# A change to a kernel

A Trainium2 kernel in raw Bass. Each change is traced through the code before it is run; then its result is given, and at the end why.

## The inputs

The reference program's inputs, by name, type and shape:

~~~text
L0_attn_x: float32 [2, 1024, 512]
L0_attn_ln_gamma: float32 [512]
L0_attn_ln_beta: float32 [512]
L0_attn_W_in: float32 [512, 8]
L0_attn_b_in: float32 [8]
L0_attn_decay_logit: float32 [8]
L0_attn_W_out: float32 [8, 512]
L0_attn_b_out: float32 [512]
L0_attn_D_skip: float32 [512]
L0_attn_W_down: float32 [512, 8]
L0_attn_b_down: float32 [8]
L0_attn_W_up: float32 [8, 512]
L0_attn_b_up: float32 [512]
L0_ffn_W1: float32 [2048, 512]
L0_ffn_W2: float32 [512, 2048]
L0_ffn_W3: float32 [2048, 512]
L1_attn_W_qkv: float32 [1536, 512]
L1_attn_b_qkv: float32 [1536]
L1_attn_W_out: float32 [512, 512]
L1_attn_b_out: float32 [512]
L1_ffn_w_gate: float32 [512, 2048]
L1_ffn_w_up: float32 [512, 2048]
L1_ffn_w_down: float32 [2048, 512]
~~~

## The kernel

This version passes the check below. Parts that the changes do not touch are left out, as marked.

~~~python
from contextlib import ExitStack
from dataclasses import dataclass
import concourse.bass as bass
from concourse import mybir
F32 = mybir.dt.float32
F32R = mybir.dt.float32r
BF16 = mybir.dt.bfloat16
ALU = mybir.AluOpType
ACT = mybir.ActivationFunctionType
AX_X = mybir.AxisListType.X
P = 128
B, S, D = 2, 1024, 512
T = B * S
NT = T // P
KD = D // P
# ... lines 16 to 18 left out
W = 512
TT = T // W
HEADS, E = 16, 32
VC = 2 * E + 1
EPS = 1e-5
def alloc(nc, ctx):
    sems = []
    def sb(name, shape, dt=F32):
        return ctx.enter_context(nc.sbuf_tensor(name, shape, dt))
    def ps(name, shape, dt=F32):
        return ctx.enter_context(nc.psum_tensor(name, shape, dt))
    def sem(name):
        sems.append(nc.alloc_semaphore(name))
        return sems[-1]
    ctx.callback(lambda: sems and nc.clear_and_free_semaphores(sems))
    return sb, ps, sem
def phase(nc, program, *args):
    program(nc, *args)
    nc.all_engine_barrier()
class Tally:
    def __init__(self, sem):
        self.sem, self.n = sem, 0
# ... lines 41 to 56 left out
def layer_zero(nc, t, ident, x_hi, x_lo, spare, half_turned, parked, raw_at, ahead):
# ... lines 58 to 64 left out
    Q = NT // QUARTERS
# ... lines 66 to 69 left out
    with ExitStack() as ctx:
        sb, ps, named = alloc(nc, ctx)
        def sem(name):
            return named("z_" + name)
# ... lines 74 to 80 left out
        at = nc.sbuf_base
# ... lines 82 to 98 left out
        stack = nc.alloc_sbuf_tensor_at("state_stack", [P, W], F32R, offset=late + 16 * D)
# ... lines 100 to 118 left out
        both = sb("both", [P, 2 * R])
# ... lines 120 to 124 left out
        rest = sb("rest", [P, NT, R])
# ... lines 126 to 140 left out
        turned, x_round, x_split = sem("turned"), sem("x_round"), sem("x_split")
# ... lines 142 to 159 left out
        block = ctx.enter_context(nc.Block())
# ... lines 161 to 341 left out
        def _(pe):
            def turn(q, k, bank):
                if k == 0:
                    pe.wait_ge(n1_done, Q * q + Q)
                for j in range(J):
                    mm = pe.transpose(bank[:, j * P:(j + 1) * P], n1[q][:, j, k * P:(k + 1) * P], ident[:, :])
                mm.then_inc(turned, 1)
# ... lines 349 to 402 left out
            def turn_wide():
                pe.wait_ge(low_kept, QUARTERS)
                for k in range(KD):
                    mm = pe.transpose(p_side[0:R + 1, 1, k * P:(k + 1) * P], wide_t[:, k, 0:R + 1], ident[:, :])
                mm.then_inc(setup_done, 1)
            def hidden(u, c, j):
# ... lines 409 to 417 left out
                for k in range(KD):
                    pe.matmul(acc[:, c % 2], gu_hi[:, c, j, k], x_hi[:, t, k], start=(k == 0), stop=False)
                    pe.matmul(acc[:, c % 2], gu_hi[:, c, j, k], x_lo[:, t, k], start=False, stop=False)
                    mm = pe.matmul(acc[:, c % 2], gu_lo[:, c, j, k], x_hi[:, t, k], start=False, stop=(k == KD - 1))
                mm.then_inc(done, 1)
            def output(u, j):
# ... lines 424 to 429 left out
                for c in range(NC):
                    pe.matmul(p_out[:, j % 2], h_hi[:, u % 2, c, rows], d_hi[:, c], start=(c == 0), stop=False)
                    pe.matmul(p_out[:, j % 2], h_hi[:, u % 2, c, rows], d_lo[:, c], start=False, stop=False)
                    mm = pe.matmul(p_out[:, j % 2], h_lo[:, u % 2, c, rows], d_hi[:, c], start=False, stop=(c == NC - 1))
                mm.then_inc(out_done, 1)
            def turn_u(q):
# ... lines 436 to 441 left out
                for j in range(J):
                    mm = pe.transpose(p_side[0:R + 1, 0, j * P:(j + 1) * P], u_tok[:, Q * q + j], ident[:, :])
                mm.then_inc(u_turned, 1)
            def widen(q, j):
                if j == 0:
                    pe.wait_ge(s_split, q + 1)
                    for i in range(J):
                        mm = pe.matmul(p_side[:, 0, R * i:R * i + R], stack[0:64 + R + 1, i * P:(i + 1) * P],
# ... lines 450 to 461 left out
            def turn_hf(q):
                pe.wait_ge(hf_done, q + 1)
                pe.wait_ge(x2_done, Q * q + 3)
                for j in range(J):
                    mm = pe.transpose(p_side[0:R + 1, 1, j * P:(j + 1) * P], hf[:, j], ident[:, :])
# ... lines 467 to 535 left out
            def turn_last(q, k, bank):
# ... lines 537 to 546 left out
                for j in range(J):
                    mm = pe.transpose(bank[:, j * P:(j + 1) * P], res[:, Q * q + j, k * P:(k + 1) * P], ident[:, :])
                mm.then_inc(turned, 1)
            def project(m):
# ... lines 551 to 555 left out
                for k in range(KD):
                    pe.matmul(ahead.bank[:, m], ahead.hi[:, i, k], x_hi[:, q, k], start=(k == 0), stop=False)
                    pe.matmul(ahead.bank[:, m], ahead.hi[:, i, k], x_lo[:, q, k], start=False, stop=False)
                    mm = pe.matmul(ahead.bank[:, m], ahead.lo[:, i, k], x_hi[:, q, k], start=False, stop=(k == KD - 1))
# ... lines 560 to 590 left out
        def _(act):
# ... lines 592 to 755 left out
        def _(dve):
# ... lines 757 to 817 left out
            def row(o, n):
# ... lines 819 to 882 left out
            def stack_hf_rest(q):
                dve.wait_ge(hf_round, 2 * q + 2)
                dve.tensor_tensor(stack[64:64 + R + 1], p_side[0:R + 1, 1], stack[0:R + 1].bitcast(F32),
                                  ALU.subtract).then_inc(hf_split, 1)
            def add_up(i):
# ... lines 888 to 890 left out
                dve.tensor_tensor(res[:, i], res[:, i], p_side[:, i % 2], ALU.add).then_inc(up_added, 1)
            def product(u, c):
# ... lines 893 to 895 left out
                dve.tensor_tensor(h, h, p_up[:, c % 2], ALU.mult).then_inc(hid_done, 1)
            def lo(u, c):
                dve.wait_ge(hi_done, NC * u + c + 1)
                dve.tensor_tensor(h_lo[:, u % 2, c], hid[:, u % 2, c], h_hi[:, u % 2, c].bitcast(F32),
                                  ALU.subtract).then_inc(lo_done, 1)
            def add(u, j):
# ... lines 902 to 909 left out
                dve.tensor_tensor(r, r, p_out[:, j % 2], ALU.add).then_inc(added, 1)
# ... lines 911 to 922 left out
            for u in range(UNITS):
# ... lines 924 to 980 left out
                for j in range(J):
                    if u >= 1:
                        add(u - 1, j)
# ... lines 984 to 993 left out
            last_moments(2)
            rsqrt(11, quarter(2), mean_neg)
            for j in range(J):
                add(UNITS - 1, j)
                dve.wait_ge(added, J * (UNITS - 1) + j + 1)
                dve.bn_stats(stats[:, 3 * Q + j], res[:, 3 * Q + j]).then_inc(step.up(), 1)
            aggregate(3)
            add_eps(quarter(3))
# ... lines 1002 to 1017 stand in the diff
    QUADS = HEADS // 4
    QK = 2 * B * 2
    BANKS = 4
    with ExitStack() as ctx:
        sb, ps, sem = alloc(nc, ctx)
        raw_w, w_hi, w_lo = ahead.raw, ahead.hi, ahead.lo
        raw_v = sb("raw_v", [P, KD, D])
        v_hi = sb("v_hi", [P, KD, D], F32R)
        v_lo = sb("v_lo", [P, KD, D], F32R)
        bias, scale, consts = ahead.bias, ahead.scale, ahead.consts
        pair_bias = sb("pair_bias", [P, 2])
        one = sb("one", [P, 1])
        val = sb("val", [P, 2, W])
        qk = [sb("qk0", [P, 2, S], F32R), qk_parts]
        v = sb("v_out", [P, BANKS, QUADS, 4, VC], F32R)
        p_job = ahead.bank
        p_v = ps("p_v", [P, BANKS, D])
        one_set, scale_done = sem("one_set"), sem("scale_done")
        w_loaded, w_rounded, w_split, job_done = ahead.loaded, ahead.rounded, ahead.split, ahead.done
        w_biased = [sem(f"w_biased{i}") for i in range(2)]
        job_used = sem("job_used")
        qk_rounded, qk_split, v_rounded, v_split = sem("qk_rounded"), sem("qk_split"), sem("v_rounded"), sem("v_split")
        mask_f = sb("mask_f", [P, 2, P])
        mask_loaded, first_loaded = sem("mask_loaded"), sem("first_loaded")
        v_stored = [sem(f"v_stored{i}") for i in range(BANKS)]
        wv_loaded, wv_rounded, wv_split, v_done = sem("wv_loaded"), sem("wv_rounded"), sem("wv_split"), sem("v_done")
        block = ctx.enter_context(nc.Block())
        @block.sync
        def _(sp):
            def load_w(quad, i, first=False):
                if not first:
                    sp.wait_ge(w_split[i], quad)
                sp.dma_start(raw_w[:, i], wqk[quad, i]).then_inc(w_loaded[i], 16)
            def body(it, last):
                if not last:
                    for i in range(2):
                        load_w(it + 1, i)
                for n in range(4):
                    sp.wait_ge(qk_split, QK * it + 2 * n + 2)
                    sp.dma_start(qk_dram[4 * it + n].rearrange("h p n -> p h n"), qk[n % 2][:].bitcast(F32))\
                        .then_inc(qk_stored[n % 2], 16)
            for k in range(KD):
                sp.dma_start(raw_v[:, k], wv[:, k]).then_inc(wv_loaded, 16)
            body(0, False)
            for m in range(NT):
                if m == 0:
                    sp.wait_ge(one_set, 2)
                sp.wait_ge(v_split, m + 1)
                b, tb = divmod(m, S // P)
                to = v_dram.rearrange("(q b) p n -> b p q n", b=B)[b, :, :, tb * 4 * VC:(tb + 1) * 4 * VC]
                sp.dma_start(to, v[:, m % BANKS].rearrange("p q h c -> p q (h c)").bitcast(F32))\
                    .then_inc(v_stored[m % BANKS], 16)
# ... lines 1070 to 1076 stand in the diff
            for b in range(B):
                load_values(sp, v_first, v_dram, 0, b, first_loaded)
            with sp.Fori(1, QUADS - 1) as it:
                body(it, False)
            body(QUADS - 1, True)
            sp.wait_ge(qk_stored[0], 16 * 2 * QUADS)
            sp.wait_ge(first_loaded, 2 * STACKS + 16 * B)
        @block.gpsimd
        def _(pool):
            def split_w(quad, i, first=False):
                pool.wait_ge(w_loaded[i], 16 * (quad + 1))
                if not first:
                    pool.wait_ge(job_done, QK * (quad - 1) + 2 * i + 6)
                pool.tensor_tensor(w_hi[:, i].rearrange("p k m -> p (k m)"), raw_w[:, i].rearrange("p k m -> p (k m)"),
                                   one[:, :].to_broadcast([P, D]), ALU.mult).then_inc(w_rounded[i], 1)
                pool.wait_ge(w_rounded[i], quad + 1)
                pool.tensor_tensor(w_lo[:, i], raw_w[:, i], w_hi[:, i].bitcast(F32), ALU.subtract).then_inc(w_split[i], 1)
            pool.memset(one[:], 1.0).then_inc(one_set, 1)
            pool.memset(v[:, :, :, :, 2 * E:].bitcast(F32), 1.0).then_inc(one_set, 1)
            pool.wait_ge(one_set, 2)
            for k in range(KD):
                pool.wait_ge(wv_loaded, 16 * KD)
# ... lines 1099 to 1104 stand in the diff
        @block.tensor
        def _(pe):
            def body(it, first):
                for m in range(BANKS if first else 0, QK):
                    i, t = m // 2 % 2, 2 * (m // 4) + m % 2
                    if m in (0, 2):
                        pe.wait_ge(w_split[i], it + 1)
                    pe.wait_ge(job_used, QK * it + m + 1 - BANKS)
                    for k in range(KD):
                        for y, (w, x) in enumerate(((w_hi, x_hi), (w_hi, x_lo), (w_lo, x_hi))):
                            mm = pe.matmul(p_job[:, m % BANKS], w[:, i, k], x[:, t, k], start=(k + y == 0),
                                           stop=(k == KD - 1 and y == 2))
                    mm.then_inc(job_done, 1)
            body(0, True)
            pe.wait_ge(wv_split, KD)
            for m in range(NT):
                if m >= BANKS:
                    pe.wait_ge(v_split, m + 1 - BANKS)
                for k in range(KD):
                    for y, (w, x) in enumerate(((v_hi, x_hi), (v_hi, x_lo), (v_lo, x_hi))):
                        mm = pe.matmul(p_v[:, m % BANKS], x[:, m // 4, k, m % 4 * P:(m % 4 + 1) * P], w[:, k], start=(k + y == 0),
                                       stop=(k == KD - 1 and y == 2))
                mm.then_inc(v_done, 1)
            with pe.Fori(1, QUADS) as it:
                body(it, False)
        @block.scalar
        def _(act):
            def body(it, first):
                for m in range(QK):
                    i = m // 2 % 2
                    act.wait_ge(job_done, QK * it + m + 1)
                    if m in (0, 2):
                        act.wait_ge(w_biased[i], it + 1)
                    if not (first and m < 2):
                        act.wait_ge(qk_split, QK * it + m - 1)
                    act.activation(val[:, m % 2], p_job[:, m % BANKS], ACT.Identity, bias=pair_bias[:, i:i + 1],
                                   scale=scale[:, 0:1]).then_inc(job_used, 1)
            act.wait_ge(consts, 32)
            body(0, True)
            for m in range(NT):
                act.wait_ge(v_done, m + 1)
                if m >= BANKS:
                    act.wait_ge(v_stored[m % BANKS], 16 * (m // BANKS))
                act.activation(v[:, m % BANKS, :, :, 0:E], p_v[:, m % BANKS].rearrange("p (q h e) -> p q h e", q=QUADS, h=4),
                               ACT.Copy).then_inc(v_rounded, 1)
            with act.Fori(1, QUADS) as it:
                body(it, False)
        @block.vector
        def _(dve):
            def body(it, first):
                for m in range(QK):
                    if m in (0, 2):
                        i = m // 2
                        if not first:
                            dve.wait_ge(job_used, QK * (it - 1) + m + 6)
                        dve.tensor_copy(pair_bias[:, i:i + 1], bias[:, bass.ds(2 * it + i, 1)]).then_inc(w_biased[i], 1)
                    part = m % 2
                    dve.wait_ge(job_used, QK * it + m + 1)
                    if part == 0 and not (first and m < 4):
                        dve.wait_ge(qk_stored[m // 2 % 2], 16 * (2 * it + m // 4))
                    hi, lo = (qk[m // 2 % 2][:, half, part * W:(part + 1) * W] for half in range(2))
                    dve.tensor_copy(hi, val[:, m % 2]).then_inc(qk_rounded, 1)
                    dve.wait_ge(qk_rounded, QK * it + m + 1)
                    dve.tensor_tensor(lo, val[:, m % 2], hi.bitcast(F32), ALU.subtract).then_inc(qk_split, 1)
            dve.wait_ge(consts, 32)
            dve.tensor_scalar(bias[:], bias[:], scale[:, 0:1], None, ALU.mult).then_inc(scale_done, 1)
            dve.wait_ge(scale_done, 1)
            body(0, True)
            for m in range(NT):
                dve.wait_ge(v_rounded, m + 1)
                dve.tensor_tensor(v[:, m % BANKS, :, :, E:2 * E], p_v[:, m % BANKS].rearrange("p (q h e) -> p q h e", q=QUADS, h=4),
                                  v[:, m % BANKS, :, :, 0:E].bitcast(F32), ALU.subtract).then_inc(v_split, 1)
            dve.wait_ge(mask_loaded, 16)
# ... lines 1178 to 1184 stand in the diff
    HB = B * 4
# ... lines 1186 to 1224 stand in the diff
            if count > 0:
# ... lines 1226 to 1353 stand in the diff
def layer_end(nc, t, x_at, x_hi, x_lo, raw, raw_in, o_stored, o_dram, sum_dram, inv_dram, parked, out):
    UNITS = TT * NG
    J = W // P
    QUADS = HEADS // 4
    FLAT = KD * P
    with ExitStack() as ctx:
        sb, ps, named = alloc(nc, ctx)
        def sem(name):
            return named("e_" + name)
# ... lines 1363 to 1367 left out
        at = nc.sbuf_base
        sb("e_hid_slab", [P, 2 * NC * W])
        hid = nc.alloc_sbuf_tensor_at("e_hid", [P, 2, NC, W], F32, offset=at)
        h_lo = nc.alloc_sbuf_tensor_at("e_h_lo", [P, 2, NC, W], F32R, offset=at)
# ... lines 1372 to 1374 left out
        top = sb("top", [P, 2, W])
        less = sb("less", [P, 2, W])
        first = sb("first", [P, 2, W], BF16)
        both = sb("both2", [P, 2, W], BF16)
        vote = sb("vote", [P, 2, W], BF16)
        bias = sb("v_bias_sb", [P, QUADS])
        b_row = sb("bo_row", [P, D])
        inv_t = sb("inv_t", [P, HEADS * T // P])
        size = 4 * KD * W
        place = [(x_at + q * size, x_at + (TT + q) * size) for q in range(TT)]
        wo_hi, wo_lo = (nc.alloc_sbuf_tensor_at(n, [P, QUADS, D], F32R, offset=place[0][i]) for i, n in enumerate(("wo_hi", "wo_lo")))
        place = place[1:] + [(gu_at, gu_at + size)]
        o_sum, o_half = ([nc.alloc_sbuf_tensor_at(f"{n}{q}", [P, QUADS, W], F32, offset=place[q][i]) for q in range(TT)]
# ... lines 1388 to 1397 left out
        stored = [sem(f"stored{q}") for q in range(TT)]
# ... lines 1399 to 1404 left out
        block = ctx.enter_context(nc.Block())
# ... lines 1406 to 1411 left out
        LAST = [("unit", u) for u in range(UNITS - 1)] + [("rows", 0), ("unit", UNITS - 1)] + [("rows", q) for q in range(1, TT)]
# ... lines 1413 to 1420 left out
        def _(sp):
# ... lines 1422 to 1438 left out
            def load_inv(n):
                q, quad = divmod(n, QUADS)
# ... lines 1441 to 1447 left out
            def load_o(q):
                sp.wait_ge(up_done, free_after(q))
                for half, to in enumerate((o_sum[q], o_half[q])):
                    sp.dma_start(to[:], o_dram[:, half, :, q * W:(q + 1) * W].rearrange("q p t -> p q t")).then_inc(o_in[q], 16)
            def store(q):
                for j in range(0, J, 2):
                    a = slice(J * q + j, J * q + j + 2)
                    sp.wait_ge(added, J * turn_of["rows", q] + j + 2)
                    sp.dma_start(rows[:, a], res[:, a]).then_inc(stored[q], 16)
            sp.dma_start(bias[:], t["v_bias"]).then_inc(const_in, 16)
# ... lines 1458 to 1462 left out
            for semaphore in o_stored:
                sp.wait_ge(semaphore, 32 * (2 * HEADS * B // len(o_stored)))
            sp.dma_start(inv_t[:], sum_dram.rearrange(flat, k=2)).then_inc(sums_in, 16)
# ... lines 1466 to 1489 left out
        def _(pool):
            step = Tally(pool_step)
            def split(k, hi, lo):
# ... lines 1493 to 1528 left out
        def _(pe):
            def hidden(u, c):
                n, g, x = NC * u + c, u // TT, u % TT
                for j, (acc, done) in enumerate(((p_gate, gate_done), (p_up, up_done))):
# ... lines 1533 to 1536 left out
                    for k in range(KD):
                        pe.matmul(acc[:, c % 2], gu_hi[:, c, j, k], x_hi[:, x, k], start=(k == 0), stop=False)
                        pe.matmul(acc[:, c % 2], gu_hi[:, c, j, k], x_lo[:, x, k], start=False, stop=False)
                        mm = pe.matmul(acc[:, c % 2], gu_lo[:, c, j, k], x_hi[:, x, k], start=False, stop=(k == KD - 1))
                    mm.then_inc(done, 1)
            def output(n, j):
                what, u = LAST[n]
# ... lines 1544 to 1559 left out
                for c in range(NC):
                    pe.matmul(bank(n, j), hi[:, c, rows], w_hi[:, c], start=(c == 0), stop=False)
                    pe.matmul(bank(n, j), hi[:, c, rows], w_lo[:, c], start=False, stop=False)
                    mm = pe.matmul(bank(n, j), lo[:, c, rows], w_hi[:, c], start=False, stop=(c == NC - 1))
# ... lines 1564 to 1574 left out
        def _(act):
            def silu(u, c):
                n = NC * u + c
                act.wait_ge(gate_done, n + 1)
                if u >= 2:
                    act.wait_ge(out_done, J * (u - 1))
                act.activation(hid[:, u % 2, c], p_gate[:, c % 2], ACT.Silu).then_inc(silu_done, 1)
                act.wait_ge(hid_done, n + 1)
                if n >= 2:
                    act.wait_ge(compared, 3 * (n // 2))
                act.activation(mag[:, c % 2], hid[:, u % 2, c], ACT.Abs).then_inc(mag_done, 1)
            def round_rows(q, quad):
                act.wait_ge(divided, QUADS * q + quad + 1)
                act.activation(o_hi[q][:, quad], o_sum[q][:, quad], ACT.Identity,
                               bias=bias[:, quad:quad + 1]).then_inc(o_round, 1)
            for u in range(UNITS):
                for c in range(1 if u == 1 else 0, NC):
                    silu(u, c)
                    if u == UNITS - 1:
                        if c == 0:
                            act.wait_ge(const_in, 32)
                        round_rows(0, c)
                if u == 0:
                    silu(1, 0)
                for c in range(NC):
                    act.wait_ge(kept, NC * u + c + 1)
                    act.activation(h_hi[:, u % 2, c], hid[:, u % 2, c], ACT.Copy).then_inc(hi_done, 1)
            for q in range(1, TT):
                for quad in range(QUADS):
                    round_rows(q, quad)
        @block.vector
        def _(dve):
# ... lines 1607 to 1613 left out
            def choose(u):
# ... lines 1615 to 1625 left out
                dve.tensor_tensor(first[:, 0], first[:, 0], lead, ALU.subtract).then_inc(step.up(), 1)
                dve.tensor_tensor(first[:, 1], first[:, 1], lead, ALU.add).then_inc(step.up(), 1)
                dve.wait_ge(step.sem, step.n)
                for c, (votes, op, bound) in enumerate(((vote[:, 0], ALU.is_ge, 1.0), (first[:, 0], ALU.is_le, 0.0),
                                                        (vote[:, 1], ALU.is_ge, 1.0), (first[:, 1], ALU.is_le, 0.0))):
                    dve.scalar_tensor_tensor(hid[:, s, c], votes, bound, hid[:, s, c], op, ALU.mult).then_inc(kept, 1)
            def product(u, c):
# ... lines 1633 to 1635 left out
                dve.tensor_tensor(hid[:, s, c], hid[:, s, c], p_up[:, c % 2], ALU.mult).then_inc(hid_done, 1)
            def keep_low(u):
                s = u % 2
                for c in range(NC):
                    dve.wait_ge(hi_done, NC * u + c + 1)
                    dve.tensor_tensor(h_lo[:, s, c], hid[:, s, c], h_hi[:, s, c].bitcast(F32),
                                      ALU.subtract).then_inc(lo_done, 1)
            def add(n):
                what, u = LAST[n]
                for j in range(J):
# ... lines 1646 to 1651 left out
                    dve.tensor_tensor(res[:, i], res[:, i], bank(n, j), ALU.add).then_inc(added, 1)
            def divide(q, quad):
                n = QUADS * q + quad
                dve.wait_ge(inv_in[n % RING], 16 * 4 * (n // RING + 1))
                dve.wait_ge(summed, n + 1)
                dve.tensor_tensor(o_sum[q][:, quad], o_sum[q][:, quad], raw[:, n % RING], ALU.mult).then_inc(divided, 1)
            def keep_rest(q, quad):
                dve.wait_ge(o_round, QUADS * q + quad + 1)
                dve.scalar_tensor_tensor(o_lo[q][:, quad], o_sum[q][:, quad], bias[:, quad:quad + 1],
                                         o_hi[q][:, quad].bitcast(F32), ALU.add, ALU.subtract).then_inc(o_split, 1)
# ... lines 1662 to 1695 left out
def two_layers(nc, t, out):
    half_turned = nc.dram_tensor("w2_half_turned", [HID // P, P, D], F32, kind="Internal").ap()
    parked = nc.dram_tensor("res_parked", [T, D], F32, kind="Internal").ap()
    qk_dram = nc.dram_tensor("qk_parked", [HEADS // 2 * B, 2, P, S], F32, kind="Internal").ap()
    v_dram = nc.dram_tensor("v_parked", [HEADS // 4 * B, P, 4 * S // P * VC], F32, kind="Internal").ap()
    o_dram = nc.dram_tensor("o_parked", [HEADS // 4, 2, P, T], F32, kind="Internal").ap()
    sum_dram = nc.dram_tensor("sum_parked", [HEADS, 4, W], F32, kind="Internal").ap()
    inv_dram = nc.dram_tensor("inv_parked", [HEADS, 4, W], F32, kind="Internal").ap()
    with ExitStack() as ctx:
        sb, _, _ = alloc(nc, ctx)
        ident = sb("ident", [P, P])
        at = nc.sbuf_base
        x_hi = sb("x_hi", [P, TT, KD, W], F32R)
        x_lo = sb("x_lo", [P, TT, KD, W], F32R)
        spare = [at + 4 * KD * (T - W), at + 4 * KD * (2 * T - W)]
        handed = alloc(nc, ctx)[2]
        qk_bias, qk_scale = sb("qk_bias", [P, HEADS // 2]), sb("qk_scale", [P, 56])
        raw0_at = nc.sbuf_base
        sb("raw0_slab", [P, 3 * KD * P])
        w_at = nc.sbuf_base + 4 * (KD * P + KD * W + 8 * S)
        early = ctx.enter_context(ExitStack())
        ahead = Ahead(nc.alloc_sbuf_tensor_at("raw_w", [P, 2, KD, P], F32, offset=raw0_at),
# ... lines 1718 to 1722 left out
        phase(nc, layer_zero, t, ident, x_hi, x_lo, spare, half_turned, parked, raw0_at, ahead)
# ... lines 1724 to 1726 left out
        o_stored = [handed(f"o_stored{i}") for i in range(4)]
# ... lines 1728 to 1731 left out
        with ExitStack() as middle:
            sb1 = alloc(nc, middle)[0]
            o_at = nc.sbuf_base
            o_both = sb1("o_both", [VC, len(o_stored), W])
            qk_parts = nc.alloc_sbuf_tensor_at("qk1", [P, 2, S], F32R, offset=o_at)
            stack = sb1("stack", [P, 2, 2, 2, S], F32R)
            assert nc.sbuf_base == w_at
            sb1("w_slab", [P, 4 * KD * P])
            v = sb1("v", [P, B, S // P, 4, VC], F32R)
            mask = sb1("mask", [P, 2, P], BF16)
# ... lines 1742 to 1748 stand in the diff
    import numpy as np
    a = {n: np.asarray(v) for n, v in inputs.items()}
    l0 = {n[8:]: v for n, v in a.items() if n.startswith("L0_attn_")}
    f32 = np.float32
    def by_chunk(w):
        return w.reshape(KD, P, -1).transpose(1, 0, 2).reshape(P, -1)
    def in_order(w):
        return w.reshape(KD, P, 8, 16, 16).transpose(3, 1, 0, 4, 2).reshape(NG, NC, P, KD, P)
# ... lines 1757 to 1759 left out
    while hadamard.shape[0] < P:
        hadamard = np.block([[hadamard, hadamard], [hadamard, -hadamard]])
    turns = np.stack([hadamard, np.kron(hadamard[:16, :16], np.eye(8, dtype=f32))], 1)
    w_qkv, b_qkv = a["L1_attn_W_qkv"], a["L1_attn_b_qkv"]
    quads = HEADS // 4
    qk = w_qkv.T.reshape(KD, P, 3, quads, 2, 2 * E)[:, :, :2].transpose(3, 4, 1, 0, 2, 5)
    v = w_qkv.T.reshape(KD, P, 3, D)[:, :, 2].transpose(1, 0, 2)
    qk_scale = np.ones((P, 1), f32)
    qk_scale[:2 * E] = f32(1) / np.sqrt(f32(E))
# ... lines 1769 to 1806 left out
~~~

## The check

Each version is built for the chip and then run in the instruction-level simulator with its race detector on. The run must end, and the outputs must be finite and agree with the reference within bounds. A version can fail by a data race, a semaphore race, a deadlock, NaN or inf, wrong values, a read of memory that it has not written, or a refusal by the build. The simulator fills memory that was never written with NaN and refuses most reads of bytes that still belong to an earlier tile.

## Change 1, to the kernel above

~~~diff
--- before.py
+++ after.py
@@ -1002,16 +1002,15 @@
             rsqrt(12, quarter(3), mean_neg)
             x_rest(2, 1)
             x_rest(3, 1)
-STACKS = 16 * 16
-def load_stack(sp, stack, qk_dram, it, n, stacked):
-    here = qk_dram[4 * it + n]
+STACKS = 16 * 12
+def load_stack(sp, slot, qk_dram, pair, stacked):
     for a in range(2):
         for what in range(2):
             r = 2 * E * what + E * a
-            for block in range(4):
+            for block in range(3):
                 half = block // 2 if what == 0 else block % 2
-                sp.dma_start(stack[E * block:E * block + E, n % 2, a, what].bitcast(F32),
-                             here[half, r:r + E, :]).then_inc(stacked, 16)
+                sp.dma_start(slot[E * block:E * block + E, a, what].bitcast(F32),
+                             qk_dram[pair][half, r:r + E, :]).then_inc(stacked, 16)
 def load_values(sp, v, v_dram, quad, b, loaded):
     sp.dma_start(v[:, b].rearrange("p t a c -> p (t a c)").bitcast(F32), v_dram[B * quad + b]).then_inc(loaded, 16)
 def project_qkv(nc, wqk, wv, masks, x_hi, x_lo, qk_dram, v_dram, stack, v_first, mask, ahead, qk_parts, qk_stored):
@@ -1070,7 +1069,7 @@
                 if m in (5, 11):
                     for i in range(2):
                         sp.wait_ge(qk_stored[i], 32)
-                    load_stack(sp, stack, qk_dram, 0, m // 6, first_loaded)
+                    load_stack(sp, stack[:, m // 6], qk_dram, m // 6, first_loaded)
             sp.dma_start(mask_f[:], masks).then_inc(mask_loaded, 16)
             for i in range(BANKS):
                 sp.wait_ge(v_stored[i], 16 * NT // BANKS)
@@ -1099,6 +1098,8 @@
                 pool.tensor_scalar(v_hi[:, k], raw_v[:, k], 1.0, 0.0, ALU.mult, ALU.add).then_inc(wv_rounded, 1)
                 pool.wait_ge(wv_rounded, k + 1)
                 pool.tensor_tensor(v_lo[:, k], raw_v[:, k], v_hi[:, k].bitcast(F32), ALU.subtract).then_inc(wv_split, 1)
+            for n in range(2):
+                pool.memset(stack[3 * E:3 * E + 1, n, :, 1].bitcast(F32), 1.0)
             with pool.Fori(1, QUADS) as quad:
                 for i in range(2):
                     split_w(quad, i)
@@ -1178,7 +1179,7 @@
             dve.tensor_copy(mask[:], mask_f[:])
             with dve.Fori(1, QUADS) as it:
                 body(it, False)
-def attention(nc, mask, stack, v, ident, qk_dram, v_dram, o_dram, sum_dram, o_both, o_stored, qk_last, load_next):
+def attention(nc, mask, stack, v, qk_dram, v_dram, o_dram, sum_dram, o_both, o_stored, qk_last, load_next):
     G = 2
     QB = 4
     QUADS = HEADS // 4
@@ -1186,39 +1187,46 @@
     ROWS = QB * G
     BL = 12
     TB = 3
+    PB = 5
     PT = 6
+    K3 = 3 * E
     OS = len(o_stored)
-    AHEAD, BEHIND = 2, 1
+    AHEAD = 2
+    OWN = (1, 4, 6, 8)
     ORDER = {
-        "tensor": [("weigh", 10, -1), ("weigh", 11, -1), ("turn", 3, 0), ("score", 1, 1), ("turn", 4, 0),
-                   ("score", 2, 1), ("turn", 5, 0), ("weigh", 0, 0), ("turn", 6, 0), ("weigh", 1, 0),
-                   ("score", 3, 1), ("turn", 7, 0), ("turn", 8, 0), ("score", 4, 1), ("weigh", 2, 0),
-                   ("weigh", 3, 0), ("turn", 9, 0), ("score", 5, 1), ("turn", 10, 0), ("weigh", 4, 0),
-                   ("weigh", 5, 0), ("score", 6, 1), ("turn", 11, 0), ("weigh", 6, 0), ("turn", 0, 1),
-                   ("score", 7, 1), ("weigh", 7, 0), ("turn", 1, 1), ("turn", 2, 1), ("weigh", 8, 0),
-                   ("score", 0, 2), ("weigh", 9, 0)],
-        "scalar": [("round", 2, 0), ("exp", 0, 1), ("round", 3, 0), ("read_o", 1, -1), ("round", 4, 0),
-                   ("round", 5, 0), ("exp", 1, 1), ("exp", 2, 1), ("round", 6, 0), ("round", 7, 0),
-                   ("exp", 3, 1), ("round", 8, 0), ("read_o", 0, 0), ("exp", 4, 1), ("round", 9, 0),
-                   ("exp", 5, 1), ("round", 10, 0), ("round", 11, 0), ("round", 0, 1), ("exp", 6, 1),
-                   ("round", 1, 1), ("exp", 7, 1)],
-        "vector": [("rest", 1, 0), ("top", 0, 1), ("rest", 2, 0), ("rest", 3, 0), ("top", 1, 1),
-                   ("top", 2, 1), ("rest", 4, 0), ("rest", 5, 0), ("top", 3, 1), ("rest", 6, 0),
-                   ("rest", 7, 0), ("top", 4, 1), ("rest", 8, 0), ("top", 5, 1), ("rest", 9, 0),
-                   ("top", 6, 1), ("rest", 10, 0), ("rest", 11, 0), ("top", 7, 1), ("rest", 0, 1)],
+        "tensor": [("weigh", 0, 0), ("weigh", 1, 0), ("score", 5, 1), ("weigh", 2, 0), ("weigh", 3, 0), ("turned", 6, 0),
+                   ("score", 6, 1), ("turned", 7, 0), ("turned", 8, 0), ("weigh", 4, 0), ("weigh", 5, 0), ("score", 7, 1),
+                   ("score", 0, 2), ("turned", 9, 0), ("turned", 10, 0), ("turned", 11, 0), ("weigh", 6, 0),
+                   ("weigh", 7, 0), ("turned", 0, 1), ("score", 1, 2), ("score", 2, 2), ("turned", 1, 1),
+                   ("turned", 2, 1), ("weigh", 8, 0), ("weigh", 9, 0), ("score", 3, 2), ("weigh", 10, 0),
+                   ("weigh", 11, 0), ("score", 4, 2), ("turned", 3, 1), ("turned", 4, 1), ("turned", 5, 1)],
+        "scalar": [("exp", 3, 0), ("exp", 4, 0), ("round", 3, 0), ("exp", 5, 0), ("round", 5, 0), ("read_o", 0, 0),
+                   ("exp", 6, 0), ("exp", 7, 0), ("exp", 8, 0), ("round", 7, 0), ("exp", 9, 0), ("exp", 10, 0),
+                   ("round", 9, 0), ("exp", 11, 0), ("round", 10, 0), ("round", 11, 0), ("exp", 0, 1),
+                   ("round", 0, 1), ("exp", 1, 1), ("exp", 2, 1), ("round", 2, 1), ("read_o", 1, 0)],
+        "vector": [("top", 4, 1), ("rest", 2, 0), ("rest", 3, 0), ("top", 5, 1), ("rest", 5, 0), ("top", 6, 1),
+                   ("rest", 7, 0), ("top", 7, 1), ("top", 0, 2), ("rest", 9, 0), ("top", 1, 2), ("top", 2, 2),
+                   ("rest", 10, 0), ("rest", 11, 0), ("rest", 0, 1), ("top", 3, 2)],
+        "gpsimd": [("divide", 4, 0), ("divide", 6, 0), ("divide", 8, 0), ("divide", 1, 1)],
+        "sync": [("stack", 2, 0), ("store", 0, 0), ("values", 0, 0), ("place", 1, 1), ("place", 0, 2), ("store", 1, 0)],
     }
     with ExitStack() as ctx:
         sb, ps, sem = alloc(nc, ctx)
-        prob = sb("prob", [P, 2, ROWS * (ROWS + 1) // 2 * P])
-        top = sb("row_top", [P, ROWS])
+        third = sb("stack_third", [P, 2, 2, S], F32R)
+        prob = sb("prob", [P, PB, W])
+        top = sb("row_top", [P, 2, ROWS], F32R)
         pt_hi = sb("pt_hi", [P, PT, W], F32R)
         pt_lo = sb("pt_lo", [P, PT, W], F32R)
         p_score = ps("p_score", [P, 2, S])
         p_turn = ps("p_turn", [P, TB, W])
         p_o = ps("p_o", [P, W])
-        stacked = [sem(f"stacked{i}") for i in range(2)]
-        scored, topped, exped = sem("scored"), sem("topped"), sem("exped")
-        turned, rounded, split, weighted = sem("turned"), sem("rounded"), sem("split"), sem("weighted")
+        slots = [stack[:, 0], stack[:, 1], third[:]]
+        stacked = [sem(f"stacked{i}") for i in range(3)]
+        scored, topped, turned, exped = sem("scored"), sem("topped"), sem("turned"), sem("exped")
+        placed = [sem(f"placed{g}") for g in range(G)]
+        rounded, split, weighted = sem("rounded"), sem("split"), sem("weighted")
+        own_rounded, own_split = sem("own_rounded"), sem("own_split")
+        ones_set = sem("ones_set")
         o_read = sem("o_read")
         v_loaded = [sem(f"v_loaded{b}") for b in range(B)]
         def wait(engine, semaphore, count):
@@ -1226,128 +1234,153 @@
                 engine.wait_ge(semaphore, count)
         def width_of(r):
             return (r + 1) * P
-        def row_at(h, r, c0, c1):
-            at = r * (r + 1) // 2 * P
-            return prob[:, h % 2, at + c0:at + c1]
         def place_of(h):
-            return h // 4, h // 2 % 2, h % 2
+            return h // 4 % 2, h // 2 % 2, h % 2
+        def slot_of(h):
+            return slots[h // 2 % 3]
         def block_of(j):
             g, kb = (0, j) if j < QB else (1, j - QB)
             return g, kb, max(0, kb - QB * g) * P
+        def owned(n):
+            return len(OWN) * (n // BL) + sum(j <= n % BL for j in OWN)
+        def wait_split(engine, n):
+            if n >= 0:
+                if n % BL in OWN:
+                    engine.wait_ge(own_split, owned(n))
+                else:
+                    engine.wait_ge(split, n + 1 - owned(n))
         def run(steps, order):
-            def heads(it, hs):
-                for h in hs:
-                    for step, n, ahead in order:
-                        head = h + ahead
-                        if not 0 <= head < HB * QUADS:
-                            continue
-                        steps[step](it + head // HB, head % HB, n)
-            heads(0, range(-AHEAD, HB * QUADS + BEHIND))
+            for h in range(-AHEAD, HB * QUADS):
+                for step, n, ahead in order:
+                    if 0 <= h + ahead < HB * QUADS:
+                        steps[step](h + ahead, n)
         block = ctx.enter_context(nc.Block())
         @block.sync
         def _(sp):
-            def next_stack(it, n):
-                sp.wait_ge(scored, 2 * ROWS * (4 * it + n - 1))
-                load_stack(sp, stack, qk_dram, it, n, stacked[n % 2])
-            def next_values(quad, b):
-                sp.wait_ge(weighted, HB * BL * quad + (b - 1) * (HB * BL // 2))
-                load_values(sp, v, v_dram, quad, b, v_loaded[b])
-            def store_o(it, h, g):
+            def next_stack(h, n):
+                pair = h // 2 + n
+                if h % 2 == 0 and pair < HEADS:
+                    wait(sp, turned, 2 * BL * (pair - 2))
+                    load_stack(sp, slots[pair % 3], qk_dram, pair, stacked[pair % 3])
+                if h == HB * (QUADS - 1):
+                    load_next(sp)
+            def next_values(h, n):
+                quad, at = divmod(h, HB)
+                if at == 0 and quad:
+                    sp.wait_ge(weighted, HB * BL * quad)
+                    load_values(sp, v, v_dram, quad, 1, v_loaded[1])
+                if at == 4 and quad + 1 < QUADS:
+                    sp.wait_ge(weighted, HB * BL * quad + HB * BL // 2)
+                    load_values(sp, v, v_dram, quad + 1, 0, v_loaded[0])
+            def place(h, g):
+                sp.wait_ge(topped, ROWS * h + QB * (g + 1))
+                wait(sp, placed[g], 16 * h)
+                sp.dma_start(slot_of(h)[K3:K3 + 1, h % 2, 0, g * W:(g + 1) * W].rearrange("o (r p) -> o p r", r=QB).bitcast(F32),
+                             top[:, h % 2, g * QB:(g + 1) * QB].bitcast(F32)).then_inc(placed[g], 16)
+            def store(h, g):
                 b, pr, a = place_of(h)
-                sp.wait_ge(o_read, G * (HB * it + h) + g + 1)
-                row, t0 = E * (2 * pr + a), b * S + g * W
-                stored = o_stored[(G * h + g) % OS]
-                sp.dma_start(o_dram[it, :, row:row + E, t0:t0 + W], o_both[0:2 * E, (G * h + g) % OS]).then_inc(stored, 16)
-                sp.dma_start(sum_dram[TT * it + G * b + g, row // E:row // E + 1], o_both[2 * E:VC, (G * h + g) % OS])\
-                    .then_inc(stored, 16)
-            def body(it, first, last):
-                for h in range(HB):
-                    for g in range(G):
-                        store_o(it, h, g)
-                    n = h // 2 + 2
-                    if h % 2 == 0 and not (last and n >= 4):
-                        next_stack(it + n // 4, n % 4)
-                    if h == 0 and not first:
-                        next_values(it, 1)
-                    if h == 4 and not last:
-                        next_values(it + 1, 0)
+                sp.wait_ge(o_read, G * h + g + 1)
+                row, t0, i = E * (2 * pr + a), b * S + g * W, (G * h + g) % OS
+                sp.dma_start(o_dram[h // HB, :, row:row + E, t0:t0 + W], o_both[0:2 * E, i]).then_inc(o_stored[i], 16)
+                sp.dma_start(sum_dram[TT * (h // HB) + G * b + g, row // E:row // E + 1], o_both[2 * E:VC, i])\
+                    .then_inc(o_stored[i], 16)
             sp.wait_ge(*qk_last)
-            for it in range(QUADS - 1):
-                body(it, it == 0, False)
-            load_next(sp)
-            body(QUADS - 1, False, True)
+            run({"stack": next_stack, "values": next_values, "place": place, "store": store}, ORDER["sync"])
         @block.tensor
         def _(pe):
-            def score(it, h, r):
-                pair, a = h // 2, h % 2
-                if r == 0 and a == 0:
-                    wait(pe, stacked[pair % 2], STACKS * (2 * it + pair // 2))
-                wait(pe, exped, ROWS * (HB * it + h) + r - 1)
-                q = stack[:, pair % 2, a, 0, r * P:(r + 1) * P]
+            def stacked_for(h):
+                if h % 2 == 0 and h >= 4:
+                    pe.wait_ge(stacked[h // 2 % 3], STACKS * (h // 6 - (0 if h // 2 % 3 == 2 else 1) + 1))
+            def score(h, r):
+                if r == 0:
+                    stacked_for(h)
+                wait(pe, topped, ROWS * h + r - 1)
+                both = slot_of(h)[0:K3, h % 2]
                 for c0 in range(0, width_of(r), W):
                     c1 = min(width_of(r), c0 + W)
-                    pe.matmul(p_score[:, r % 2, c0:c1], q, stack[:, pair % 2, a, 1, c0:c1], start=True,
+                    pe.matmul(p_score[:, r % 2, c0:c1], both[:, 0, r * P:(r + 1) * P], both[:, 1, c0:c1], start=True,
                               stop=c1 < width_of(r))
                 pe.matmul(p_score[:, r % 2, r * P:(r + 1) * P], mask[:, 1], mask[:, 0], start=False,
                           stop=True).then_inc(scored, 1)
-            def turn(it, h, j):
+            def turned_score(h, j):
                 g, kb, c0 = block_of(j)
                 if kb == 0:
-                    pe.wait_ge(exped, ROWS * (HB * it + h) + QB * (g + 1))
-                wait(pe, split, BL * (HB * it + h) + j - TB + 1)
-                for i in range(c0 // P, QB):
-                    mm = pe.transpose(p_turn[:, (BL * h + j) % TB, i * P:(i + 1) * P],
-                                      row_at(h, QB * g + i, kb * P, (kb + 1) * P), ident[:, :])
+                    pe.wait_ge(placed[g], 16 * (h + 1))
+                if (h, j) == (4, 0):
+                    pe.wait_ge(ones_set, 1)
+                wait(pe, exped, BL * h + j - TB + 1)
+                both = slot_of(h)[0:K3 + 1, h % 2]
+                to = p_turn[:, (BL * h + j) % TB]
+                mm = pe.matmul(to[:, c0:W], both[:, 1, kb * P:(kb + 1) * P], both[:, 0, g * W + c0:(g + 1) * W], start=True,
+                               stop=kb < QB * g)
+                if kb >= QB * g:
+                    mm = pe.matmul(to[:, c0:c0 + P], mask[:, 0], mask[:, 1], start=False, stop=True)
                 mm.then_inc(turned, 1)
-            def weigh(it, h, j):
+            def weigh(h, j):
                 b, pr, a = place_of(h)
                 g, kb, c0 = block_of(j)
                 if j == 0 and h % 4 == 0:
-                    wait(pe, v_loaded[b], 16 * it)
+                    wait(pe, v_loaded[b], 16 * (h // HB))
                 if kb == 0:
-                    wait(pe, o_read, G * (HB * it + h) + g)
-                pe.wait_ge(split, BL * (HB * it + h) + j + 1)
+                    wait(pe, o_read, G * h + g)
+                wait_split(pe, BL * h + j)
                 lhs = v[:, b, kb, 2 * pr + a]
                 slot = (BL * h + j) % PT
                 pe.matmul(p_o[0:VC, c0:W], lhs, pt_hi[:, slot, c0:W], start=(kb == 0), stop=False)
                 pe.matmul(p_o[0:VC, c0:W], lhs, pt_lo[:, slot, c0:W], start=False,
                           stop=(j in (QB - 1, BL - 1))).then_inc(weighted, 1)
-            run({"engine": pe, "score": score, "turn": turn, "weigh": weigh}, ORDER["tensor"])
+            run({"score": score, "turned": turned_score, "weigh": weigh}, ORDER["tensor"])
         @block.scalar
         def _(act):
-            def exp(it, h, r):
-                b, pr, a = place_of(h)
-                act.wait_ge(topped, ROWS * (HB * it + h) + r + 1)
-                wait(act, turned, BL * (HB * it + h - 2) + (r + 1 if r < QB else QB + r + 1))
-                act.activation(row_at(h, r, 0, width_of(r)), p_score[:, r % 2, 0:width_of(r)], ACT.Exp,
-                               bias=top[:, r:r + 1]).then_inc(exped, 1)
-            def round_block(it, h, j):
+            def exp(h, j):
                 g, kb, c0 = block_of(j)
-                act.wait_ge(turned, BL * (HB * it + h) + j + 1)
-                wait(act, weighted, BL * (HB * it + h) + j - PT + 1)
-                act.activation(pt_hi[:, (BL * h + j) % PT, c0:W], p_turn[:, (BL * h + j) % TB, c0:W],
-                               ACT.Copy).then_inc(rounded, 1)
-            def read_o(it, h, g):
-                act.wait_ge(weighted, BL * (HB * it + h) + (BL if g else QB))
-                if (it, h, g) == (0, 0, 0):
+                n = BL * h + j
+                act.wait_ge(turned, n + 1)
+                wait_split(act, n - PB)
+                act.activation(prob[:, n % PB, c0:W], p_turn[:, n % TB, c0:W], ACT.Exp).then_inc(exped, 1)
+            def round_block(h, j):
+                g, kb, c0 = block_of(j)
+                n = BL * h + j
+                act.wait_ge(exped, n + 1)
+                wait(act, weighted, n - PT + 1)
+                act.activation(pt_hi[:, n % PT, c0:W], prob[:, n % PB, c0:W], ACT.Copy).then_inc(rounded, 1)
+            def read_o(h, g):
+                act.wait_ge(weighted, BL * h + (BL if g else QB))
+                if (h, g) == (0, 0):
                     act.wait_ge(*qk_last)
-                wait(act, o_stored[(G * h + g) % OS], 32 * (G * HB // OS * it + (G * h + g) // OS))
-                act.activation(o_both[:, (G * h + g) % OS], p_o[0:VC, :], ACT.Copy).then_inc(o_read, 1)
-            run({"engine": act, "exp": exp, "round": round_block, "read_o": read_o}, ORDER["scalar"])
+                i = (G * h + g) % OS
+                wait(act, o_stored[i], 32 * ((G * h + g) // OS))
+                act.activation(o_both[:, i], p_o[0:VC, :], ACT.Copy).then_inc(o_read, 1)
+            run({"exp": exp, "round": round_block, "read_o": read_o}, ORDER["scalar"])
         @block.vector
         def _(dve):
-            def top_row(it, h, r):
-                dve.wait_ge(scored, ROWS * (HB * it + h) + r + 1)
-                wait(dve, exped, ROWS * (HB * it + h - 1) + r + 1)
-                dve.tensor_reduce(top[:, r:r + 1], p_score[:, r % 2, 0:width_of(r)], AX_X, ALU.max,
+            def top_row(h, r):
+                dve.wait_ge(scored, ROWS * h + r + 1)
+                if r % QB == 0:
+                    wait(dve, placed[r // QB], 16 * (h - 1))
+                dve.tensor_reduce(top[:, h % 2, r:r + 1], p_score[:, r % 2, 0:width_of(r)], AX_X, ALU.max,
                                   negate=True).then_inc(topped, 1)
-            def rest(it, h, j):
+            def rest(h, j):
                 g, kb, c0 = block_of(j)
-                slot = (BL * h + j) % PT
-                dve.wait_ge(rounded, BL * (HB * it + h) + j + 1)
-                dve.tensor_tensor(pt_lo[:, slot, c0:W], p_turn[:, (BL * h + j) % TB, c0:W], pt_hi[:, slot, c0:W].bitcast(F32),
+                n = BL * h + j
+                dve.wait_ge(rounded, n + 1 - owned(n))
+                dve.tensor_tensor(pt_lo[:, n % PT, c0:W], prob[:, n % PB, c0:W], pt_hi[:, n % PT, c0:W].bitcast(F32),
                                   ALU.subtract).then_inc(split, 1)
-            run({"engine": dve, "top": top_row, "rest": rest}, ORDER["vector"])
+            run({"top": top_row, "rest": rest}, ORDER["vector"])
+        @block.gpsimd
+        def _(pool):
+            def divide(h, j):
+                g, kb, c0 = block_of(j)
+                n = BL * h + j
+                pool.wait_ge(exped, n + 1)
+                wait(pool, weighted, n - PT + 1)
+                pool.tensor_scalar(pt_hi[:, n % PT, c0:W], prob[:, n % PB, c0:W], 1.0, 0.0, ALU.mult, ALU.add)\
+                    .then_inc(own_rounded, 1)
+                pool.wait_ge(own_rounded, owned(n))
+                pool.tensor_tensor(pt_lo[:, n % PT, c0:W], prob[:, n % PB, c0:W], pt_hi[:, n % PT, c0:W].bitcast(F32),
+                                   ALU.subtract).then_inc(own_split, 1)
+            pool.memset(third[K3:K3 + 1, :, 1].bitcast(F32), 1.0).then_inc(ones_set, 1)
+            run({"divide": divide}, ORDER["gpsimd"])
 RING = 4
 def gate_up_block(t, k):
     return t["wgu1"][k // 8, k % 8 // 2][:, k % 2].rearrange("p k m -> p (k m)")
@@ -1742,7 +1775,7 @@
             phase(nc, project_qkv, t["wqk"], t["wv"], t["masks"], x_hi, x_lo, qk_dram,
                   v_dram, stack, v, mask, ahead, qk_parts, qk_stored)
             early.close()
-            phase(nc, attention, mask, stack, v, ident, qk_dram, v_dram, o_dram, sum_dram, o_both, o_stored,
+            phase(nc, attention, mask, stack, v, qk_dram, v_dram, o_dram, sum_dram, o_both, o_stored,
                   (qk_stored[1], 16 * 2 * HEADS // 4), load_first_blocks)
         phase(nc, layer_end, t, at, x_hi, x_lo, raw, raw_in, o_stored, o_dram, sum_dram, inv_dram, parked, out)
 def lay_out(inputs):
~~~

### Trace

1. The diff, in order.
- `STACKS` goes from 256 to 192, and `load_stack` takes one slot and writes three 32-row blocks, partitions 0–95.
- `project_qkv` loads pairs 0 and 1 into `stack[:, 0]` and `stack[:, 1]`, and Pool sets partition 96 of their key side to 1.0.
- `attention` drops `ident`, adds `third`, shrinks `prob` to five 512-column slots, and makes `top` F32R `[P,2,8]`.
- New semaphores are `placed[g]`, `own_rounded`, `own_split`, `ones_set` and a third `stacked`. `exped` and `turned` now count blocks.
- Sync adds `place`. Tensor recomputes transposed scores. Scalar does exp and round, Vector does top and rest, and Pool does `divide`.
- The call site drops `ident`.

2. Stack loads. Two `a` × two `what` × three blocks make 12 DMAs, 12·16 = 192, which equals `STACKS`. The end of the projection waits 2·192 + 32, which agrees. Query blocks hold halves 0,0,1 and key blocks 0,1,0, giving hi·hi, hi·lo and lo·hi. The lo·lo term is dropped, which is small.

3. Who writes partition 96 before `both = slot_of(h)[0:K3 + 1, h % 2]` is read? The key side of slots 0 and 1 comes from the Pool memset in the projection, `[1,2,1024]` per slot, starting at partition 96. It has no increment, but `phase` ends in `nc.all_engine_barrier()`. The key side of `third` comes from the memset with `ones_set`, and PE waits for it at (4,0), the first head on pair 2. Loads touch partitions 0–95 only, so the ones survive. The query side comes from `place`, and PE waits `placed[g] >= 16 * (h + 1)` at j = 0 and j = 4. All bytes have a writer.

4. `place` operands. The source is `[128,4]` at `top[:, h % 2, g*4:...]`. The destination is partition 96, 512 elements, viewed as `[1,128,4]` with steps 1 and 128. Both walk p, then r, so element (p,r) lands at column 128r+p, the right query. Dim 0 has size 1 and later dims step inside the row, as the Trainium skill's DMA page demands. The strided last dim gives one descriptor per element, 512 in all, far below 65,535. Could the build object to rank 3 against rank 2, or to the strided last dim? No printed line settles it. It remains a risk.

5. Reuse of `top`. `top(h,0)` and `top(h,4)` wait `placed[g] >= 16(h-1)`, which means head h-2 was copied. SP waits `placed[g] >= 16h` before issuing head h, so two DMAs never fill one count together. Row 96's previous reader is `turned(h-6)`. `topped` for h follows `scored` for h, which follows that matmul on PE. The skill's TensorE page says matmuls complete in program order. Closed.

6. Stack slots. Pair p overwrites pair p-3 after `turned >= 24(p-2)`: pair 3 waits 24, which is heads 0 and 1 finished. PE's counts are: pair 2, slot 2, 0-0+1 = 1; pair 3, slot 0, 1-1+1 = 1; pair 5, slot 2, 2; pair 15, slot 0, 5-1+1 = 5 loads (3,6,9,12,15). All agree.

7. PSUM. `p_score` has 4 banks, `p_turn` 3 and `p_o` 1, in all 8. Score r waits `topped >= 8h+r-1`, so r-2 is read, and Vector is its only reader. Turned n waits `exped >= n-2`, so n-3 is read, and Scalar is its only reader. `p_o` is guarded by `o_read` at j = 0 and 4. No bank is shared while in use.

8. Owned counts. OWN = 1,4,6,8. `owned(4)` = 2 and `owned(12)` = 4. Vector and Scalar handle 0,2,3,5,7,9,10,11 in rising order, head 0 starting at h = -1. Rest 5 waits rounded 6-2 = 4, counting 0,2,3,5, which is correct. Pool handles 1,4,6,8, also rising. `exp` n waits for the split of n-5, which ends both readers of that `prob` slot. Each rounding waits `weighted >= n-5`, so PE has finished n-6. Vector's write of `pt_lo` inherits that through `rounded`. Pool waits `own_rounded` between its dependent instructions, and its operands are all SBUF.

9. Could the orders deadlock? At h = -2 PE does scores 0–4, with Vector tops 0–3, and SP places (0,0) at topped 4. At h = -1 score 6 needs topped 5, from top 4, Vector's first step. Turned (0,0) has its placement. Turned (0,4) needs placed[1] = 16, reached after topped 8. Turned (0,5) needs exped 3, and Scalar does exp 0,1,2. Rest (0,0) needs rounded 1, fed by turned (0,0).

10. Middle trip, h = 0. Weigh 3 needs rest 3, round 3 and exp 3, all fed by turned 3. Weigh 4 needs `o_read` 1, from read_o after weigh 3. Turned 11 needs exped 9; exp 8 needs the split of 3. Turned (1,0) needs exped 10; exp 9 follows round 7 (weighted 2) and own split 4. Score (2,1) needs topped 16, where top (1,7) follows rest 7. Weigh 10 needs rest 10, after top (2,2) and score (2,2), both earlier. Turned (1,5) needs exped 15; exp (1,2) needs the split of 9. SP's place (2,0) needs score (2,3). No cycle appears. The last heads only drop future steps, and head 31 still has its turns, exps and weighs.

11. Values, stores and numbers. Values loads wait weighted 96·quad and 96·quad+48, after the last readers of `v[:, 1]` and `v[:, 0]`. Each `o_stored[i]` gets 16 visits of 32, reaching the 512 that the last layer waits for. `load_next` runs once, at h = 24. The transposed mask product `mask[:, 0]`, `mask[:, 1]` is the transpose of the score mask. The rounded maximum is one factor per query and cancels with the sums row.

12. Space. `prob` was 36,864 bytes; now 16,384 + 10,240 plus a slightly larger `top`, so it shrinks. `top` as an F32R output of a max reduction is not an accumulation of sums, though the builder's rule for it is not printed.

13. Weighing. No cycle or unwritten read was found. The riskiest access is the DMA into partition 96, closed by `pe.wait_ge(placed[g], 16 * (h + 1))` and the wait for `placed` in `top_row`. A possible build refusal of that DMA's shape or of the F32R reduction remains, which no printed line shows. The forecast is a pass.

Verdict before the run: it passes the check (chance of passing: 73 in 100).

### Result

The version was refused by the build.

~~~text
ValueError: Your last dimension for stack ap.ap=[[8192, 1], [1, 128], [128, 4]] isn't contiguous! This results in O(n) DMAs for 1 element each. Fix or silence with `dma_start(..., allow_slow_non_contiguous=True)` or `with nc.allow_non_contiguous_dma(reason=...)`, which add [1, 1] padding
  line 1258, in attention: @block.sync
  line 1288, in _: run({"stack": next_stack, "values": next_values, "place": place, "store": store}, ORDER["sync"])
  line 1256, in run: steps[step](h + ahead, n)
  line 1278, in place: sp.dma_start(slot_of(h)[K3:K3 + 1, h % 2, 0, g * W:(g + 1) * W].rearrange("o (r p) -> o p r", r=QB).bitcast(F32),
~~~

## Why change 1 failed

Another version passed the same check. Against the failing version (the hunks that bear on the fault; 5 others are left out):

~~~diff
--- before.py
+++ after.py
@@ -1208,7 +1211,8 @@
                    ("rest", 7, 0), ("top", 7, 1), ("top", 0, 2), ("rest", 9, 0), ("top", 1, 2), ("top", 2, 2),
                    ("rest", 10, 0), ("rest", 11, 0), ("rest", 0, 1), ("top", 3, 2)],
         "gpsimd": [("divide", 4, 0), ("divide", 6, 0), ("divide", 8, 0), ("divide", 1, 1)],
-        "sync": [("stack", 2, 0), ("store", 0, 0), ("values", 0, 0), ("place", 1, 1), ("place", 0, 2), ("store", 1, 0)],
+        "sync": [("place", 4, 1), ("store", 0, 0), ("values", 0, 0), ("place", 5, 1), ("place", 6, 1), ("place", 7, 1),
+                 ("stack", 2, 0), ("place", 0, 2), ("place", 1, 2), ("place", 2, 2), ("place", 3, 2), ("store", 1, 0)],
     }
     with ExitStack() as ctx:
         sb, ps, sem = alloc(nc, ctx)
@@ -1272,11 +1276,12 @@
                 if at == 4 and quad + 1 < QUADS:
                     sp.wait_ge(weighted, HB * BL * quad + HB * BL // 2)
                     load_values(sp, v, v_dram, quad + 1, 0, v_loaded[0])
-            def place(h, g):
-                sp.wait_ge(topped, ROWS * h + QB * (g + 1))
-                wait(sp, placed[g], 16 * h)
-                sp.dma_start(slot_of(h)[K3:K3 + 1, h % 2, 0, g * W:(g + 1) * W].rearrange("o (r p) -> o p r", r=QB).bitcast(F32),
-                             top[:, h % 2, g * QB:(g + 1) * QB].bitcast(F32)).then_inc(placed[g], 16)
+            def place(h, r):
+                sp.wait_ge(topped, ROWS * h + r + 1)
+                if r % QB == 0:
+                    wait(sp, placed[r // QB], 16 * QB * h)
+                sp.dma_start(slot_of(h)[K3:K3 + 1, h % 2, 0, r * P:(r + 1) * P].bitcast(F32),
+                             top[:, h % 2, r:r + 1].bitcast(F32)).then_inc(placed[r // QB], 16)
             def store(h, g):
                 b, pr, a = place_of(h)
                 sp.wait_ge(o_read, G * h + g + 1)
@@ -1305,7 +1310,7 @@
             def turned_score(h, j):
                 g, kb, c0 = block_of(j)
                 if kb == 0:
-                    pe.wait_ge(placed[g], 16 * (h + 1))
+                    pe.wait_ge(placed[g], 16 * QB * (h + 1))
                 if (h, j) == (4, 0):
                     pe.wait_ge(ones_set, 1)
                 wait(pe, exped, BL * h + j - TB + 1)
@@ -1357,7 +1362,7 @@
             def top_row(h, r):
                 dve.wait_ge(scored, ROWS * h + r + 1)
                 if r % QB == 0:
-                    wait(dve, placed[r // QB], 16 * (h - 1))
+                    wait(dve, placed[r // QB], 16 * QB * (h - 1))
                 dve.tensor_reduce(top[:, h % 2, r:r + 1], p_score[:, r % 2, 0:width_of(r)], AX_X, ALU.max,
                                   negate=True).then_inc(topped, 1)
             def rest(h, j):
~~~

The build stops in `place`. The destination `slot_of(h)[K3:K3 + 1, h % 2, 0, g * W:(g + 1) * W].rearrange("o (r p) -> o p r", r=QB)` is one partition seen as 128 by 4. A partition of `stack` holds 2·2·2·1024 = 8192 elements, which gives the printed `[[8192, 1], [1, 128], [128, 4]]`. The last dimension has 4 elements at a step of 128, so it has no contiguous run.

The message states the deciding rule: such a last dimension is refused unless it is explicitly allowed, and neither escape is used. The Trainium skill's DMA page agrees on the cost, one descriptor per element, and advises a contiguous last dimension.

The repair makes one DMA per row. Its destination `[K3:K3 + 1, h % 2, 0, r * P:(r + 1) * P]` is 128 contiguous elements, and its source is `top[:, h % 2, r:r + 1]`. The refused pattern is removed, with no flag set, so this cures it rather than silencing the check. The source now gives one element per partition, where it gave four before.

The counts follow: four DMAs of 16 per group make 64, so PE waits `16 * QB * (h + 1)`, Vector waits `16 * QB * (h - 1)`, and `place` waits `16 * QB * h` at each group's first row. The sync order lists eight `place` steps in place of two.

On a chip. The build refuses this version, so no program exists and nothing reaches a chip.

The trace in hindsight. Step 4 reached the right line and the right arithmetic ("The strided last dim gives one descriptor per element, 512 in all, far below 65,535") but tested it only against the hang limit. It asked whether the build would object, answered "No printed line settles it", and step 13 still forecast a pass.

The skill's DMA page lists a non-contiguous last dimension as a pattern to rearrange away. The other printed DMA rearranges, such as `"h p n -> p h n"` and `"q p t -> p q t"`, keep a contiguous axis last; `place` alone puts the stepped axis there. That contrast deserved more weight than the descriptor count, though the page speaks of cost, not refusal.

The doubts about the F32R reduction in steps 12 and 13 were unfounded: the passing version keeps that `tensor_reduce` into the F32R `top`.

Step 3 relied on the phase barrier for the two Pool memsets. No run shown tests that reliance, since the refused version never ran.

Step 1 says that `exped` and `turned` now count blocks. Only `exped` changed: the old `turn` already incremented `turned` once per block.

To carry over. When a change adds a DMA that scatters through a `rearrange`, write out both access patterns as [step, count] and check that the last dimension has step 1. If it does not, look for an explicit allowance, since this build refused the pattern at 512 descriptors, far below the hang limit.
